# A change to a kernel

A Trainium2 kernel in Tile. Each change is traced through the code before it is run; then its result is given, and at the end why.

## The inputs

From the reference program:

~~~python
kernel_name = 'mk_conv_preact_d1_conv_nchw128_9bf02f'
def setup_inputs(seed: int = 0):
    np.random.seed(seed)
    _w = jnp.asarray
    def _rec_inputs():
        import jax
        import jax.numpy as jnp
        _gk = jax.random.key(seed)
        x = -0.000296 + 1 * jax.random.normal(jax.random.fold_in(_gk, 1), (160, 128, 32, 32), jnp.float32)
        return x
    x = _rec_inputs()
    def _L0_conv_setup():
        import jax, jax.numpy as jnp
        import numpy as np
        N = 5
        IN_CH = 128
        OUT_CH = 128
        K = 3
        STRIDE = 1
        PAD = 1
        RES_DENOS = (3.0, 5.0)
        def _ste_floor(v):
            return v + jax.lax.stop_gradient(jnp.floor(v) - v)
        key = jax.random.key(seed)
        kx, ku = jax.random.split(key)
        D = IN_CH * OUT_CH * K * K
        x = jax.random.normal(kx, (160, IN_CH, 32, 32), dtype=jnp.float32)
        U = jax.random.normal(ku, (N, D), dtype=jnp.float32) * jnp.sqrt(2.0 / D).astype(jnp.float32)
        return {'x': x, 'U': U}
    _L0_conv_all = _L0_conv_setup()
    _L0_conv_in = {k: v for k, v in _L0_conv_all.items() if k in ('U', )}
    del _L0_conv_all
    return {
        "x": x,
        "L0_conv_U": _L0_conv_in["U"],
    }
~~~

## The kernel

This version passes the check below.

~~~python
from contextlib import ExitStack
import concourse.bass as bass
import concourse.tile as tile
from concourse import mybir
from concourse._compat import with_exitstack
from concourse.masks import make_identity
F32 = mybir.dt.float32
I32 = mybir.dt.int32
MM = mybir.dt.float16
ALU = mybir.AluOpType
ACTF = mybir.ActivationFunctionType
AX = mybir.AxisListType
PSUM = bass.MemoryType.PSUM
N_SETS = 5
GROUP = 4
TAPS = 9
ROW = 3
EPS = 1e-5
NB = 2
LAST = 4
LIFT = 2.0**14
LEAST, MOST = 2.0**-10, 0.04
WIDEST = 40.0
class Steps:
    def __init__(self, nc, pool):
        self.nc = nc
        self.pool = pool
        self.s1, self.s2, self.lift = (self.col(tag) for tag in ("s1", "s2", "lift"))
        self.parts1, self.parts2 = (
            tuple(self.col(tag + part) for part in ("r", "n", "nhi", "nlo"))
            for tag in ("s1", "s2")
        )
        self.far = self.col("fari", I32)
    def col(self, tag, dt=F32):
        return self.pool.tile([self.nc.NUM_PARTITIONS, 1], dt, tag=tag, name=tag)
    def from_range(self, extg):
        nc, col = self.nc, self.col
        def divide_exact(tag, q1, a, m):
            q0, rem = col(tag + "q0"), col(tag + "rem")
            yield nc.vector.tensor_scalar_mul(q0, a, 1.0 / m)
            yield nc.vector.scalar_tensor_tensor(rem, q0, -(m - 1.0), a, ALU.mult, ALU.add)
            yield nc.vector.tensor_sub(rem, rem, q0)
            yield nc.vector.scalar_tensor_tensor(q1, rem, 1.0 / m, q0, ALU.mult, ALU.add)
        def parts(out, s):
            r, neg, hi, lo = out
            yield nc.vector.tensor_scalar_mul(neg, s, -1.0)
            yield nc.vector.reciprocal(r, s)
            yield nc.vector.tensor_single_scalar(
                hi.bitcast(I32), neg.bitcast(I32), -4096, op=ALU.bitwise_and
            )
            yield nc.vector.tensor_sub(lo, neg, hi)
        span = col("span")
        yield nc.vector.tensor_reduce(span, extg, AX.X, ALU.add)
        yield from divide_exact("s1", self.s1, span, 3.0)
        yield from parts(self.parts1, self.s1)
        yield from divide_exact("s2", self.s2, self.s1, 5.0)
        yield nc.vector.tensor_scalar_mul(self.lift, self.s2, LIFT)
        yield from parts(self.parts2, self.s2)
        self.span, self.big = span, col("big")
        yield nc.vector.tensor_reduce(self.big, extg, AX.X, ALU.max)
    def choose(self):
        nc, far = self.nc, self.col("far")
        nc.vector.scalar_tensor_tensor(
            far, self.span, WIDEST, self.big, ALU.mult, ALU.is_lt
        )
        for limit, op in ((MOST, ALU.is_gt), (LEAST, ALU.is_lt)):
            nc.vector.scalar_tensor_tensor(far, self.s2, limit, far, op, ALU.max)
        nc.vector.tensor_copy(self.far, far)
    def nearest(self, pool, v, parts, name, dt, by_scalar=False):
        tag = "ns" if by_scalar else "nn"
        n = pool.tile(list(v.shape), dt, tag=tag, name=f"{tag}_{name}")
        engine = self.nc.scalar.mul if by_scalar else self.nc.vector.tensor_scalar_mul
        engine(n, v, parts[0])
        return n
    def floor_div(self, k, v, n, t, below, parts):
        nc = self.nc
        r, _, hi, lo = parts
        yield nc.vector.scalar_tensor_tensor(t, n, hi, v, ALU.mult, ALU.add)
        yield nc.vector.scalar_tensor_tensor(t, n, lo, t, ALU.mult, ALU.add)
        yield nc.vector.scalar_tensor_tensor(t, t, r, n, ALU.mult, ALU.add)
        yield nc.vector.tensor_tensor(below, t, n, ALU.is_lt)
        yield nc.vector.tensor_sub(k, n, below)
    def quantise(self, pool, un, name, dt, by_scalar=False):
        ints = mybir.dt.int16 if dt == MM else I32
        yield (nn := self.nearest(pool, un, self.parts1, name, ints, by_scalar))
        tt, k1, k2, rest = (
            pool.tile(list(un.shape), kind, tag=tag, name=f"{tag}_{name}")
            for tag, kind in (("tt", F32), ("k1", dt), ("k2", dt), ("rest", F32))
        )
        below = pool.tile(list(un.shape), MM, tag="lt", name=f"lt_{name}") if dt == MM else tt
        yield from self.floor_div(k1, un, nn, tt, below, self.parts1)
        yield self.nc.vector.scalar_tensor_tensor(
            rest, k1, self.parts1[1], un, ALU.mult, ALU.add
        )
        yield (nn := self.nearest(pool, rest, self.parts2, name + "_2", ints))
        yield from self.floor_div(k2, rest, nn, tt, below, self.parts2)
        return k1, k2
def run(steps):
    while True:
        try:
            next(steps)
        except StopIteration as end:
            return end.value
def group_mean_matrix(nc, pool):
    P = nc.NUM_PARTITIONS
    gavg = pool.tile([P, P // GROUP, GROUP], F32, tag="gavg", name="gavg")
    nc.gpsimd.memset(gavg, 1.0 / GROUP)
    nc.gpsimd.affine_select(
        out=gavg, in_=gavg, compare_op=ALU.is_ge, fill=0.0, base=0,
        pattern=[[-GROUP, P // GROUP], [0, GROUP]], channel_multiplier=1,
    )
    nc.gpsimd.affine_select(
        out=gavg, in_=gavg, compare_op=ALU.is_ge, fill=0.0, base=GROUP - 1,
        pattern=[[GROUP, P // GROUP], [0, GROUP]], channel_multiplier=-1,
    )
    return gavg.rearrange("p g k -> p (g k)")
class Statistics:
    size = 1024
    def __init__(self, nc, small, psum, gavg, mhalf, nb, scale, name):
        self.nc, self.small, self.psum, self.gavg, self.mhalf = nc, small, psum, gavg, mhalf
        self.nb, self.scale, self.name = nb, scale, name
        self.mv = self.tile("mv", [nb, 2])
    def tile(self, tag, shape):
        return self.small.tile(
            [self.nc.NUM_PARTITIONS, *shape], F32, tag=tag, name=f"{tag}{self.name}"
        )
    def image(self, j, image):
        half = image.shape[1] // 2
        st = self.small.tile(
            [self.nc.NUM_PARTITIONS, 2, 6], F32, tag="st", name=f"st{self.name}_{j}"
        )
        for h in range(2):
            self.nc.vector.bn_stats(st[:, h, :], image[:, h * half : (h + 1) * half])
        both = self.tile("both", [2])
        self.nc.vector.bn_aggr(both, st)
        self.nc.vector.tensor_scalar_mul(self.mv[:, j, 0:1], both[:, 0:1], -1.0)
        self.nc.vector.tensor_scalar_mul(
            self.mv[:, j, 1:2], both[:, 1:2], float(image.shape[1])
        )
    def image_sum(self, j, image, junk):
        self.nc.scalar.activation(
            junk, image, ACTF.Copy, scale=-1.0 / image.shape[1],
            accum_out=self.mv[:, j, 0:1],
        )
    def image_square(self, j, image, junk):
        self.nc.scalar.activation(
            junk, image, ACTF.Square, bias=self.mv[:, j, 0:1],
            accum_out=self.mv[:, j, 1:2],
        )
    def means(self):
        self.pg = self.psum.tile(
            [self.nc.NUM_PARTITIONS, 2, self.nb], F32, tag="pg", name=f"pg{self.name}"
        )
        self.nc.tensor.matmul(
            self.pg[:, 0, :], self.gavg, self.mv[:, :, 0], start=True, stop=True
        )
    def deviations(self):
        nc, mv = self.nc, self.mv
        self.ngm = self.tile("ngm", [self.nb])
        nc.scalar.copy(self.ngm, self.pg[:, 0, :])
        self.dv = self.tile("dv", [self.nb])
        nc.gpsimd.tensor_tensor(self.dv, mv[:, :, 0], self.ngm, ALU.subtract)
        nc.gpsimd.tensor_scalar_mul(self.dv, self.dv, self.size**0.5)
        nc.gpsimd.tensor_tensor(self.dv, self.dv, self.dv, ALU.mult)
        nc.gpsimd.tensor_tensor(self.dv, self.dv, mv[:, :, 1], ALU.add)
    def variances(self):
        self.nc.tensor.matmul(self.pg[:, 1, :], self.gavg, self.dv, start=True, stop=True)
    def deviation(self):
        nc = self.nc
        ve = self.tile("ve", [self.nb])
        nc.scalar.activation(
            ve, self.pg[:, 1, :], ACTF.Copy, scale=1.0 / self.size, bias=EPS
        )
        self.rstd = self.tile("rstd", [self.nb])
        nc.gpsimd.tensor_tensor(self.rstd, ve, self.mhalf[:, : self.nb], ALU.pow)
    def scales(self):
        nc = self.nc
        nc.gpsimd.tensor_scalar_mul(self.rstd, self.rstd, self.scale)
        self.shift = self.tile("shift", [self.nb])
        nc.gpsimd.tensor_tensor(self.shift, self.ngm, self.rstd, ALU.mult)
        self.twice = self.tile("twice", [self.nb])
        nc.gpsimd.tensor_scalar_mul(self.twice, self.ngm, 2.0)
def general_path(tc, keep, steps, x, u, out):
    nc = tc.nc
    IMGS, C, H, W = x.shape
    P = nc.NUM_PARTITIONS
    xv = x.rearrange("(b n) c h w -> n c b (h w)", n=N_SETS)
    ov = out.rearrange("(b n) c h w -> n c b (h w)", n=N_SETS)
    uv = u.rearrange("n (o i k) -> n o i k", o=C, k=TAPS)
    far = nc.values_load(steps.far[0:1, 0:1], min_val=0, max_val=1)
    with tc.If(far > 0), ExitStack() as ctx:
        one = ctx.enter_context(tc.tile_pool(name="g_one", bufs=1))
        psum = ctx.enter_context(tc.tile_pool(name="g_psum", bufs=1, space=PSUM))
        ident = one.tile([P, P], F32, tag="ident", name="g_ident")
        make_identity(nc, ident)
        gavg = group_mean_matrix(nc, one)
        mhalf = one.tile([P, 1], F32, tag="mhalf", name="g_mhalf")
        nc.gpsimd.memset(mhalf, -0.5)
        pad = one.tile([P, H + 2, W + 2], F32, tag="pad", name="g_pad")
        nc.gpsimd.memset(pad, 0.0)
        for n in range(N_SETS):
            un = one.tile([P, C, TAPS], F32, tag="u", name=f"g_u{n}")
            nc.sync.dma_start(un, uv[n])
            wn = one.tile([P, C, TAPS], F32, tag="w", name=f"g_w{n}")
            k1, k2 = run(steps.quantise(one, un, f"g{n}", F32))
            nc.vector.tensor_scalar_mul(wn, k1, steps.s1)
            nc.vector.scalar_tensor_tensor(wn, k2, steps.s2, wn, ALU.mult, ALU.add)
            wt = one.tile([P, TAPS, C], F32, tag="wt", name=f"g_wt{n}")
            for k in range(TAPS):
                pt = psum.tile([P, C], F32, tag="pt", name=f"g_pt{n}_{k}")
                nc.tensor.transpose(pt, wn[:, :, k], ident)
                nc.scalar.copy(wt[:, k, :], pt)
            with tc.For_i(0, IMGS // N_SETS, 1) as b:
                xt = one.tile([P, H * W], F32, tag="xt", name=f"g_xt{n}")
                nc.sync.dma_start(xt, xv[n, :, bass.ds(b, 1), :])
                stats = Statistics(nc, one, psum, gavg, mhalf, 1, 1.0, f"g{n}")
                stats.image(0, xt)
                stats.means()
                stats.deviations()
                stats.variances()
                stats.deviation()
                stats.scales()
                nc.vector.tensor_scalar(
                    pad[:, 1 : H + 1, 1 : W + 1],
                    xt.rearrange("p (h w) -> p h w", w=W),
                    stats.ngm, stats.rstd, ALU.add, ALU.mult,
                )
                pc = psum.tile([P, 2, H * W // 2], F32, tag="pc", name=f"g_pc{n}")
                for tap in range(TAPS):
                    kh, kw = divmod(tap, 3)
                    for h in range(2):
                        r0 = h * (H // 2) + kh
                        nc.tensor.matmul(
                            pc[:, h, :].rearrange("p (h w) -> p h w", w=W),
                            wt[:, tap, :],
                            pad[:, r0 : r0 + H // 2, kw : kw + W],
                            start=(tap == 0),
                            stop=(tap == TAPS - 1),
                        )
                xh = xt.rearrange("p (h f) -> p h f", h=2)
                nc.vector.tensor_add(xh, xh, pc)
                nc.sync.dma_start(ov[n, :, bass.ds(b, 1), :], xt)
class Main:
    STAT_LEAD = 14
    LOAD_LEAD = 20
    STEADY = 7
    BY_VECTOR = (8, 10, 11, 14, 19, 24, 29, 34)
    EARLY = 8
    FIRST = 3
    COLS = (1, 0, 2)
    G, SUM, DIFF, MINUS_G2 = slice(0, 3), 3, 4, 5
    def __init__(self, tc, ctx, keep, x, u, out):
        nc = self.nc = tc.nc
        self.imgs, C, self.H, self.W = x.shape
        P = self.P = nc.NUM_PARTITIONS
        assert C == P and self.H * self.W == 1024
        self.per_set = self.imgs // N_SETS
        self.xv = x.rearrange("(b n) c h w -> n c b (h w)", n=N_SETS)
        self.ov = out.rearrange("(b n) c h w -> n c b (h w)", n=N_SETS)
        self.uv = u.rearrange("n (o i k) -> n o i k", o=C, k=TAPS)
        def pool(name, bufs, **kw):
            return ctx.enter_context(tc.tile_pool(name=name, bufs=bufs, **kw))
        self.const = pool("const", 1)
        self.qpool = pool("quant", 1)
        self.wpool = pool("weights", 2)
        self.upool = pool("u", 1)
        self.xpool = pool("x", 12)
        self.zpool = pool("z", 3)
        self.parts = pool("parts", 5)
        self.rows = pool("rows", 4)
        self.wide = pool("wide", 1)
        self.wide_parts = pool("wide_parts", 2)
        self.evac = pool("evac", 2)
        self.sums = pool("sums", 4)
        self.unread = pool("unread", 1)
        self.small = pool("small", 3)
        self.ps_eo = pool("ps_eo", 2, space=PSUM)
        self.ps_m = pool("ps_m", 1, space=PSUM)
        self.ps_stat = pool("ps_stat", 1, space=PSUM)
        self.ps_tr = pool("ps_tr", 1, space=PSUM)
        self.steps = Steps(nc, keep)
        self.chunks, self.z, self.hi, self.v, self.eo, self.m = {}, {}, {}, {}, {}, {}
        self.sum = {}
        self.wts = {}
        self.columns = []
        cuts = [0, 2, 4, 8, 12, 16, 20, *range(24, self.imgs + 1, 8)]
        self.groups = [range(a, b) for a, b in zip(cuts, cuts[1:])]
        self.group_of = {i: k for k, g in enumerate(self.groups) for i in g}
        self.stats = {}
    def place(self, i):
        return divmod(i, self.per_set)
    def space(self, name):
        return self.xpool.tile([self.P, NB, 1024], F32, tag="xt", name=name)
    def load_set(self, n):
        self.us[n] = self.upool.tile([self.P, self.P, TAPS], F32, tag="u", name=f"u{n}")
        self.nc.sync.dma_start(self.us[n], self.uv[n])
    def load(self, c, single=False):
        xt = self.space(f"xt{c}")
        self.chunks[c] = xt
        n, b = self.place(c * NB)
        if not single:
            self.nc.sync.dma_start(xt, self.xv[n, :, b : b + NB, :])
            return
        for j in range(NB):
            self.nc.sync.dma_start(xt[:, j, :], self.xv[n, :, b + j, :])
    def image(self, i):
        return self.chunks[i // NB][:, i % NB, :]
    def weight_range(self, us):
        nc, P = self.nc, self.P
        pieces = [us[0][:, : P // 2], us[0][:, P // 2 :], *us[1:]]
        ext = self.const.tile([P, 2, len(pieces)], F32, tag="ext", name="ext")
        for k, piece in enumerate(pieces):
            nc.vector.tensor_reduce(ext[:, 0, k : k + 1], piece, AX.XY, ALU.max)
            nc.vector.tensor_reduce(
                ext[:, 1, k : k + 1], piece, AX.XY, ALU.min, negate=True
            )
        ext1 = self.const.tile([P, 2], F32, tag="ext1", name="ext1")
        nc.vector.tensor_reduce(ext1, ext, AX.X, ALU.max)
        return ext1
    def over_partitions(self, ext1, ident):
        nc, P = self.nc, self.P
        rows = self.ps_tr.tile([1, 2, P], F32, tag="pt", name="rows")
        for k in range(2):
            nc.tensor.transpose(rows[:, k, :], ext1[:, k : k + 1], ident)
        top = self.const.tile([1, 2], F32, tag="top", name="top")
        nc.vector.tensor_reduce(top, rows, AX.X, ALU.max)
        spread = self.ps_tr.tile([P, 2], F32, tag="pt", name="spread")
        nc.tensor.matmul(spread, self.ones, top, start=True, stop=True)
        return spread
    def make_column(self, n, col, by_scalar=False):
        nc, P = self.nc, self.P
        un = self.us[n].rearrange("o i (r c) -> o i r c", c=ROW)[:, :, :, col]
        k1, k2 = yield from self.steps.quantise(self.qpool, un, f"{n}_{col}", MM, by_scalar)
        if n == 0:
            parts = ((k1, self.ident5), (k2, self.ident))
            self.keep_column(n, col, self.turn_column(n, col, parts))
        else:
            m = self.qpool.tile([P, P, ROW], MM, tag="m", name=f"m{n}_{col}")
            nc.vector.scalar_tensor_tensor(m, k1, 5.0, k2, ALU.mult, ALU.add)
            self.columns.append((n, col, ((m, self.ident),)))
            yield
    def turn_column(self, n, col, parts):
        nc, P = self.nc, self.P
        pt = self.ps_tr.tile([P, ROW, P], F32, tag="pt", name=f"pt{n}_{col}")
        for k in range(ROW):
            for j, (part, diagonal) in enumerate(parts):
                nc.tensor.matmul(
                    pt[:, k, :], part[:, :, k], diagonal,
                    start=(j == 0), stop=(j == len(parts) - 1),
                )
        return pt
    def keep_column(self, n, col, pt):
        nc, P = self.nc, self.P
        wt = self.wpool.tile([P, 6, P], MM, tag=f"wt{col}", name=f"wt{n}_{col}")
        half = self.qpool.tile([P, ROW, P], MM, tag="half", name=f"half{n}_{col}")
        outer = self.qpool.tile([P, P], MM, tag="outer", name=f"outer{n}_{col}")
        nc.scalar.mul(wt[:, self.G, :], pt, 2.0 / LIFT)
        nc.scalar.mul(half, pt, 1.0 / LIFT)
        nc.gpsimd.tensor_tensor(outer, half[:, 0, :], half[:, 2, :], ALU.add)
        nc.gpsimd.tensor_tensor(wt[:, self.SUM, :], outer, half[:, 1, :], ALU.add)
        nc.gpsimd.tensor_tensor(wt[:, self.DIFF, :], outer, half[:, 1, :], ALU.subtract)
        nc.gpsimd.tensor_scalar_mul(wt[:, self.MINUS_G2, :], wt[:, 2, :], -1.0)
        self.wts[n, col] = wt
    def by_vector(self, i):
        return i in self.BY_VECTOR
    def measure(self, i, stages=(0, 1)):
        k = self.group_of[i]
        g = self.groups[k]
        if k not in self.stats:
            self.stats[k] = Statistics(
                self.nc, self.small, self.ps_stat, self.gavg, self.mhalf, len(g),
                self.steps.lift, k,
            )
        st, j, image = self.stats[k], i - g.start, self.image(i)
        if self.by_vector(i):
            st.image(j, image)
            return
        for s in stages:
            junk = self.unread.tile([self.P, 1024], MM, tag="junk", name=f"junk{i}_{s}")
            (st.image_sum, st.image_square)[s](j, image, junk)
    def normalise(self, i):
        nc = self.nc
        st = self.stats[self.group_of[i]]
        j = i - self.groups[self.group_of[i]].start
        z = self.zpool.tile([self.P, 1024], F32, tag="z", name=f"z{i}")
        nc.scalar.activation(
            z, self.image(i), ACTF.Identity,
            bias=st.shift[:, j : j + 1], scale=st.rstd[:, j : j + 1],
        )
        self.z[i] = z
    def high_part(self, i):
        hi = self.parts.tile([self.P, self.H, self.W], MM, tag="hi", name=f"hi{i}")
        self.nc.scalar.copy(hi.rearrange("p h w -> p (h w)"), self.z[i])
        self.hi[i] = hi
    def combined(self, i):
        return self.STEADY <= i < self.imgs and i % 2 == 1
    def column_of(self, i):
        k = self.group_of[i]
        j = i - self.groups[k].start
        return self.stats[k], slice(j, j + 1)
    def outer_rows(self, i):
        nc, P, H, W = self.nc, self.P, self.H, self.W
        st, j = self.column_of(i)
        v = self.v[i] = self.wide.tile([P, 2048], F32, tag="v", name=f"v{i}")
        x = self.image(i)
        minus, last = st.ngm[:, j], (H - 1) * W
        nc.gpsimd.tensor_scalar(v[:, :W], x[:, W : 2 * W], minus, -1.0, ALU.add, ALU.mult)
        nc.gpsimd.tensor_scalar(
            v[:, last : H * W], x[:, last - W : last], minus, 1.0, ALU.add, ALU.mult
        )
    def combine(self, i):
        nc, H, W = self.nc, self.H, self.W
        st, j = self.column_of(i)
        v, x, last = self.v[i], self.image(i), (H - 1) * W
        nc.vector.tensor_sub(v[:, W:last], x[:, : last - W], x[:, 2 * W :])
        pairs = x.rearrange("p (i a w) -> p a i w", a=2, w=W)
        s, t = (v[:, k : k + 512].rearrange("p (i w) -> p i w", w=W) for k in (1024, 1536))
        nc.vector.scalar_tensor_tensor(
            s, pairs[:, 0], st.twice[:, j], pairs[:, 1], ALU.add, ALU.add
        )
        nc.vector.tensor_sub(t, pairs[:, 1], pairs[:, 0])
    def high_combined(self, i):
        st, j = self.column_of(i)
        vh = self.wide_parts.tile([self.P, 2048], MM, tag="vh", name=f"vh{i}")
        self.nc.scalar.mul(vh, self.v[i], st.rstd[:, j])
        self.hi[i] = vh
    def low_combined(self, i):
        st, j = self.column_of(i)
        vl = self.rows.tile([self.P, 2048], MM, tag="rows", name=f"vl{i}")
        self.nc.vector.scalar_tensor_tensor(
            vl, self.v[i], st.rstd[:, j], self.hi[i], ALU.mult, ALU.subtract
        )
        self.v[i] = vl
    def low_part(self, i):
        lo = self.los[i % len(self.los)]
        self.nc.vector.tensor_sub(
            lo[:, 1 : self.H + 1, :].rearrange("p h w -> p (h w)"),
            self.z.pop(i),
            self.hi[i].rearrange("p h w -> p (h w)"),
        )
        return lo
    def combinations(self, i):
        nc, P, H, W = self.nc, self.P, self.H, self.W
        lo = self.los[i % len(self.los)]
        rows = self.v[i] = self.rows.tile([P, 2048], MM, tag="rows", name=f"rows{i}")
        d, st = self.halves(rows)
        yield nc.vector.tensor_sub(d, lo[:, 0:H, :], lo[:, 2 : H + 2, :])
        pairs = lo[:, 1 : H + 1, :].rearrange("p (i a) w -> p a i w", a=2)
        yield nc.vector.tensor_add(st[:, 0], pairs[:, 0], pairs[:, 1])
        yield nc.vector.tensor_sub(st[:, 1], pairs[:, 1], pairs[:, 0])
    def halves(self, v):
        return (
            v[:, :1024].rearrange("p (h w) -> p h w", w=self.W),
            v[:, 1024:].rearrange("p (a i w) -> p a i w", a=2, w=self.W),
        )
    def taps(self, i, part, col, target, last, halves=(0, 1)):
        nc, H, W = self.nc, self.H, self.W
        tile, top = part
        n, _ = self.place(i)
        dw = col - 1
        c0, c1 = max(0, -dw), W - max(0, dw)
        for k in (1, 0, 2):
            for h in halves:
                h0 = h * (H // 2)
                r0, r1 = max(h0, 1 - k), min(h0 + H // 2, H + 1 - k)
                s0 = r0 + k - 1 + top
                nc.tensor.matmul(
                    target[:, h, r0 - h0 : r1 - h0, c0:c1],
                    self.wts[n, col][:, k, :],
                    tile[:, s0 : s0 + r1 - r0, c0 + dw : c1 + dw],
                    start=(i < self.FIRST and col == self.COLS[0] and k == 1 and top == 0),
                    stop=(last and k == 2),
                    skip_group_check=True,
                )
    def banks(self, pool, tag, i):
        return pool.tile([self.P, 2, self.H // 2, self.W], F32, tag=tag, name=f"{tag}{i}")
    def warm_up(self, count):
        zeros = self.los[3].rearrange("p h w -> p (h w)")
        if "warm" not in self.m:
            self.m["warm"] = self.banks(self.ps_m, "m", "warm")
        for _ in range(count):
            self.nc.tensor.matmul(
                self.m["warm"][:, 0].rearrange("p i w -> p (i w)"), zeros[:, :128],
                zeros[:, :512], start=True, stop=True,
            )
    def direct_hi(self, i, col):
        if i not in self.eo:
            self.eo[i] = self.banks(*((self.ps_eo, "eo") if i < 2 else (self.ps_m, "m")), i)
        self.taps(i, (self.hi[i], 0), col, self.eo[i], False)
    def direct_lo(self, i, col):
        lo = self.los[i % len(self.los)]
        self.taps(i, (lo, 1), col, self.eo[i], col == self.COLS[-1])
    def product(self, target, i, kind, source, col, start, stop):
        n, _ = self.place(i)
        dw = col - 1
        c0, c1 = max(0, -dw), self.W - max(0, dw)
        self.nc.tensor.matmul(
            target[:, :, c0:c1],
            self.wts[n, col][:, kind, :],
            source[:, :, c0 + dw : c1 + dw],
            start=start,
            stop=stop,
            skip_group_check=True,
        )
    def both(self, i):
        return [self.halves(v) for v in ([self.hi[i]] if self.combined(i) else []) + [self.v[i]]]
    def sums_of_pairs(self, i):
        m = self.m[i] = self.banks(self.ps_m, "m", i)
        both = self.both(i)
        for a, kind in enumerate((self.SUM, self.DIFF)):
            for col in self.COLS:
                for j, (_, st) in enumerate(both):
                    self.product(
                        m[:, a], i, kind, st[:, a], col,
                        col == self.COLS[0] and j == 0,
                        col == self.COLS[-1] and j == len(both) - 1,
                    )
    def conv(self, i, on_the_way):
        if self.FIRST < i < self.imgs - 1:
            self.sums_of_pairs(i + 1)
        for halves in ((0,), (1,)) if i == self.imgs - 1 else ((0, 1),):
            for col in self.COLS:
                if col == self.COLS[2] and i == self.FIRST:
                    self.sums_of_pairs(i + 1)
                if col != self.COLS[0] and halves[-1] == 1:
                    on_the_way(col)
                self.rest_of_column(i, col, halves)
        del self.v[i]
    def rest_of_column(self, i, col, halves):
        eo, both = self.eo[i], self.both(i)
        if not self.combined(i):
            self.taps(i, (self.hi[i], 0), col, eo, False, halves)
        for a, kind in enumerate((0, self.MINUS_G2)):
            for j, (d, _) in enumerate(both):
                for h in halves:
                    rows = slice(h * 16 + a, h * 16 + 16, 2)
                    to = eo[:, h].rearrange("p (i a) w -> p a i w", a=2)[:, a]
                    self.product(
                        to, i, kind, d[:, rows, :], col, False,
                        col == self.COLS[-1] and a == 1 and j == len(both) - 1,
                    )
    def leave(self, i):
        m2 = self.evac.tile([self.P, self.H // 2, self.W], F32, tag="m2", name=f"m2_{i}")
        self.nc.scalar.copy(m2, self.m[i][:, 1])
        self.m[i] = self.m[i], m2
    def pairs(self, i, between=lambda: None):
        nc = self.nc
        m, m2 = self.m.pop(i)
        eo = self.eo[i] = self.banks(self.ps_eo, "eo", i)
        rows = eo.rearrange("p h (i a) w -> p (h i) a w", a=2)
        nc.vector.tensor_add(rows[:, :, 0], m[:, 0], m2)
        between()
        nc.vector.tensor_sub(rows[:, :, 1], m[:, 0], m2)
    def by_hand(self, i):
        return i < self.FIRST or i >= self.imgs - LAST
    def residual(self, i):
        nc = self.nc
        eo = self.eo.pop(i).rearrange("p h r w -> p (h r w)")
        del self.hi[i]
        n, b = self.place(i)
        if not self.by_hand(i):
            self.sum[i] = self.sums.tile([self.P, 1024], F32, tag="sum", name=f"sum{i}")
            nc.scalar.mul(self.sum[i], eo, 0.5)
            return
        xj = self.image(i)
        halves = [slice(0, 512), slice(512, 1024)] if i == self.imgs - 1 else [slice(0, 1024)]
        for h in halves:
            nc.vector.scalar_tensor_tensor(
                xj[:, h], eo[:, h], 0.5, xj[:, h], ALU.mult, ALU.add
            )
            if i >= self.imgs - LAST:
                nc.sync.dma_start(self.ov[n, :, b, h], xj[:, h])
    def accumulate(self, i):
        if i in self.sum:
            self.nc.gpsimd.dma_start(self.image(i), self.sum.pop(i), accum_op=ALU.add)
    def store(self, i):
        if 0 <= i < self.imgs - LAST and i % NB == NB - 1:
            n, b = self.place(i)
            self.nc.sync.dma_start(
                self.ov[n, :, b - NB + 1 : b + 1, :], self.chunks[i // NB]
            )
    def run(self):
        nc, P = self.nc, self.P
        self.us = {}
        for n in range(N_SETS):
            if n == 0:
                un = self.upool.tile([P, P, TAPS], F32, tag="u", name="u0")
            else:
                un = self.space(f"range{n}").rearrange("p j e -> p (j e)")[:, : P * TAPS]
                un = un.rearrange("p (i k) -> p i k", k=TAPS)
            half = P // 2 if n == 0 else P
            for c in range(0, P, half):
                nc.sync.dma_start(un[:, c : c + half], self.uv[n][:, c : c + half])
            self.us[n] = un
        for c in range(6):
            self.load(c, single=c < 2)
        warm = self.const.tile([P, 1], F32, tag="warm", name="warm")
        nc.vector.memset(warm, 0.0)
        nc.scalar.copy(warm, warm)
        ident = self.const.tile([P, P], F32, tag="ident", name="ident")
        make_identity(nc, ident)
        self.ident = self.const.tile([P, P], MM, tag="ident16", name="ident16")
        nc.gpsimd.tensor_copy(self.ident, ident)
        self.ident5 = self.const.tile([P, P], MM, tag="ident5", name="ident5")
        nc.gpsimd.tensor_scalar_mul(self.ident5, ident, 5.0)
        self.gavg = group_mean_matrix(nc, self.const)
        self.mhalf = self.const.tile([P, 8], F32, tag="mhalf", name="mhalf")
        nc.gpsimd.memset(self.mhalf, -0.5)
        self.los = []
        for k in range(4):
            lo = self.const.tile([P, self.H + 2, self.W], MM, tag=f"lo{k}", name=f"lo{k}")
            nc.gpsimd.memset(lo, 0.0)
            self.los.append(lo)
        self.ones = self.const.tile([1, P], F32, tag="ones", name="ones")
        nc.vector.memset(self.ones, 1.0)
        spread = self.over_partitions(self.weight_range(list(self.us.values())), ident)
        def take(steps, count):
            for _ in range(count):
                next(steps, None)
        def measure(stage, *images):
            for i in images:
                self.measure(i, (stage,))
        def parts(i):
            self.normalise(i)
            self.high_part(i)
        chain = self.steps.from_range(spread)
        first, second, third = (
            self.make_column(0, col, by_scalar=col != self.COLS[0]) for col in self.COLS
        )
        for ahead in (8, 1, 1, 1, 1, 1, 3, 1, 1, 1):
            take(chain, ahead)
            take(first, 1)
        run(chain)
        measure(0, 0, 1)
        measure(1, 0, 1)
        self.stats[0].means()
        self.stats[0].deviations()
        measure(0, 2, 3)
        self.stats[0].variances()
        self.stats[0].deviation()
        take(second, 1)
        measure(1, 2)
        self.stats[0].scales()
        measure(1, 3)
        self.stats[1].means()
        self.stats[1].deviations()
        self.warm_up(14)
        parts(0)
        self.stats[1].variances()
        self.stats[1].deviation()
        self.stats[1].scales()
        self.normalise(1)
        run(first)
        self.warm_up(7)
        self.high_part(1)
        parts(2)
        take(second, 2)
        self.low_part(0)
        take(second, 2)
        self.low_part(1)
        take(second, 2)
        self.low_part(2)
        for i in range(self.FIRST):
            self.direct_hi(i, self.COLS[0])
        for i in range(self.FIRST):
            self.direct_lo(i, self.COLS[0])
        measure(0, 4, 5)
        take(third, 1)
        measure(1, 4)
        run(second)
        measure(1, 5)
        parts(3)
        measure(0, 6, 7)
        measure(1, 6, 7)
        for i in range(self.FIRST):
            self.direct_hi(i, self.COLS[1])
            if i == self.FIRST - 1:
                run(third)
            self.direct_lo(i, self.COLS[1])
        self.stats[2].means()
        self.stats[2].deviations()
        self.low_part(3)
        run(self.combinations(3))
        self.steps.choose()
        ready, middle, measured, loaded = [], [], self.EARLY, 6
        later, turned = iter(()), []
        for i in range(self.imgs):
            n, b = self.place(i)
            def on_the_way(col):
                if col == self.COLS[1]:
                    for st in ready:
                        st.means()
                    for *column, parts in self.columns:
                        turned.append((column, self.turn_column(*column, parts)))
                    self.columns.clear()
                if col == self.COLS[2]:
                    for st in middle:
                        st.variances()
            if i < self.FIRST:
                if i == self.FIRST - 1:
                    self.sums_of_pairs(self.FIRST)
                j = (i - 1) % self.FIRST
                self.direct_hi(j, self.COLS[2])
                self.direct_lo(j, self.COLS[2])
                if i == 0:
                    self.stats[2].variances()
                    self.stats[2].deviation()
                    self.stats[2].scales()
                for col in self.COLS:
                    on_the_way(col)
            else:
                j = i - 1
                self.conv(i, on_the_way)
            ahead = i + min(10 + i // 4, self.STAT_LEAD + 1)
            to_measure = range(measured, min(self.imgs, ahead))
            measured += len(to_measure)
            if n + 1 < N_SETS:
                if b == (2 if n == 0 else 0):
                    self.load_set(n + 1)
                if b == (4 if n == 0 else 2):
                    later = (s for col in self.COLS for s in self.make_column(n + 1, col))
            by_scalar = [k for k in to_measure if not self.by_vector(k)]
            by_vector = [k for k in to_measure if self.by_vector(k)]
            if i < self.FIRST:
                if i == 0:
                    measure(0, 8, 9, 10)
                    self.normalise(4)
                    self.high_part(4)
                if i == 2:
                    self.leave(3)
                    self.normalise(5)
                    measure(1, 9)
                    self.high_part(5)
                    self.pairs(3)
                    self.low_part(4)
                    run(self.combinations(4))
                self.residual(j)
                if i == 1:
                    measure(0, 11)
            else:
                rows = iter(())
                if self.combined(i + 2):
                    self.low_combined(i + 2)
                elif i + 2 < self.imgs:
                    self.low_part(i + 2)
                    take(later, 1)
                    rows = self.combinations(i + 2)
                    take(rows, 2)
                if i > self.FIRST and self.by_hand(j):
                    self.residual(j)
                for k in by_scalar:
                    self.measure(k, (0,))
                if i > self.FIRST and not self.by_hand(j):
                    self.residual(j)
                    self.accumulate(j)
                if self.combined(i + 4):
                    self.outer_rows(i + 4)
                part = i + 3 < self.imgs and not self.combined(i + 3)
                if i + 1 < self.imgs:
                    self.leave(i + 1)
                if part:
                    self.normalise(i + 3)
                    self.high_part(i + 3)
                if self.combined(i + 3):
                    self.high_combined(i + 3)
                for k in by_scalar:
                    self.measure(k, (1,))
            for st in middle:
                st.deviation()
                st.scales()
            for st in ready:
                st.deviations()
            for column, pt in turned:
                self.keep_column(*column, pt)
            turned = []
            if i >= self.FIRST:
                if i + 1 < self.imgs:
                    self.pairs(i + 1, lambda: take(rows if i % 2 == 0 else later, 1))
                run(rows)
                if self.combined(i + 4):
                    self.combine(i + 4)
                else:
                    take(later, 1)
                if b == self.per_set - 4:
                    run(later)
            middle, ready = ready, []
            if i >= self.FIRST:
                measure(0, *by_vector)
            for k in to_measure:
                group = self.group_of[k]
                if k + 1 == self.groups[group].stop:
                    ready.append(self.stats[group])
            self.store(i - 2)
            while loaded * NB < min(self.imgs, i + self.LOAD_LEAD):
                self.load(loaded)
                loaded += 1
        self.residual(self.imgs - 1)
@with_exitstack
def preact_conv_kernel(
    ctx: ExitStack,
    tc: tile.TileContext,
    x: bass.AP,
    u: bass.AP,
    out: bass.AP,
):
    keep = ctx.enter_context(tc.tile_pool(name="keep", bufs=1))
    with ExitStack() as main_ctx, tc.manual_schedule():
        main = Main(tc, main_ctx, keep, x, u, out)
        main.run()
    general_path(tc, keep, main.steps, x, u, out)
_INS = ["x", "L0_conv_U"]
_OUTS = [((160, 128, 32, 32), "float32")]
def kernel(**inputs):
    import numpy as _np
    import concourse.bacc as _bacc
    import concourse.tile as _tile
    from concourse import mybir as _mybir
    from concourse.bass_utils import run_bass_kernel_spmd as _run
    nc = _bacc.Bacc("TRN2", target_bir_lowering=False, num_devices=1)
    arrays, args = {}, []
    for name in _INS:
        a = _np.ascontiguousarray(inputs[name])
        arrays[f"in_{name}_dram"] = a
        args.append(nc.dram_tensor(f"in_{name}_dram", a.shape, _mybir.dt.from_np(a.dtype), kind="ExternalInput").ap())
    for i, (shape, dtype) in enumerate(_OUTS):
        dt = _mybir.dt.from_np(_np.dtype(dtype))
        args.append(nc.dram_tensor(f"out_{i}_dram", shape, dt, kind="ExternalOutput").ap())
    with _tile.TileContext(nc) as tc:
        preact_conv_kernel(tc, *args)
    r = _run(nc, [arrays], core_ids=[0])
    got = tuple(r.results[0][f"out_{i}_dram"] for i in range(len(_OUTS)))
    return got[0]
~~~

## The check

Each version is built for the chip and then run in the instruction-level simulator with its race detector on. The run must end, and the outputs must be finite and agree with the reference within bounds. A version can fail by a data race, a semaphore race, a deadlock, NaN or inf, wrong values, a read of memory that it has not written, or a refusal by the build. The simulator fills memory that was never written with NaN and refuses most reads of bytes that still belong to an earlier tile. Tile gives a tile its slot at its first write; tiles of one tag take their slots in the order in which the code first writes them, while other ready work may be reordered; a deadlock over slots is found when the kernel is built.

## Change 1, to the kernel above

~~~diff
--- before.py
+++ after.py
@@ -242,9 +242,10 @@
                 nc.sync.dma_start(ov[n, :, bass.ds(b, 1), :], xt)
 class Main:
     STAT_LEAD = 14
-    LOAD_LEAD = 20
+    LOAD_LEAD = 18
     STEADY = 7
     BY_VECTOR = (8, 10, 11, 14, 19, 24, 29, 34)
+    THIRDS = 146
     EARLY = 8
     FIRST = 3
     COLS = (1, 0, 2)
@@ -264,14 +265,14 @@
         self.qpool = pool("quant", 1)
         self.wpool = pool("weights", 2)
         self.upool = pool("u", 1)
-        self.xpool = pool("x", 12)
+        self.xpool = pool("x", 11)
         self.zpool = pool("z", 3)
         self.parts = pool("parts", 5)
         self.rows = pool("rows", 4)
-        self.wide = pool("wide", 1)
-        self.wide_parts = pool("wide_parts", 2)
+        self.wide = pool("wide", 2)
+        self.wide_parts = pool("wide_parts", 3)
         self.evac = pool("evac", 2)
-        self.sums = pool("sums", 4)
+        self.sums = pool("sums", 3)
         self.unread = pool("unread", 1)
         self.small = pool("small", 3)
         self.ps_eo = pool("ps_eo", 2, space=PSUM)
@@ -279,7 +280,8 @@
         self.ps_stat = pool("ps_stat", 1, space=PSUM)
         self.ps_tr = pool("ps_tr", 1, space=PSUM)
         self.steps = Steps(nc, keep)
-        self.chunks, self.z, self.hi, self.v, self.eo, self.m = {}, {}, {}, {}, {}, {}
+        self.pair = self.ps_m.tile([P, 2, self.H // 2, self.W], F32, tag="m", name="m")
+        self.chunks, self.z, self.hi, self.v, self.eo, self.m2 = {}, {}, {}, {}, {}, {}
         self.sum = {}
         self.wts = {}
         self.columns = []
@@ -393,7 +395,9 @@
         self.nc.scalar.copy(hi.rearrange("p h w -> p (h w)"), self.z[i])
         self.hi[i] = hi
     def combined(self, i):
-        return self.STEADY <= i < self.imgs and i % 2 == 1
+        if i < self.STEADY or i >= self.imgs:
+            return False
+        return i % 2 == 1 if i < self.THIRDS else i % 3 != 1
     def column_of(self, i):
         k = self.group_of[i]
         j = i - self.groups[k].start
@@ -472,20 +476,18 @@
                     stop=(last and k == 2),
                     skip_group_check=True,
                 )
-    def banks(self, pool, tag, i):
-        return pool.tile([self.P, 2, self.H // 2, self.W], F32, tag=tag, name=f"{tag}{i}")
+    def bank_pair(self, i):
+        return self.ps_eo.tile([self.P, 2, self.H // 2, self.W], F32, tag="eo", name=f"eo{i}")
     def warm_up(self, count):
         zeros = self.los[3].rearrange("p h w -> p (h w)")
-        if "warm" not in self.m:
-            self.m["warm"] = self.banks(self.ps_m, "m", "warm")
         for _ in range(count):
             self.nc.tensor.matmul(
-                self.m["warm"][:, 0].rearrange("p i w -> p (i w)"), zeros[:, :128],
+                self.pair[:, 0].rearrange("p i w -> p (i w)"), zeros[:, :128],
                 zeros[:, :512], start=True, stop=True,
             )
     def direct_hi(self, i, col):
         if i not in self.eo:
-            self.eo[i] = self.banks(*((self.ps_eo, "eo") if i < 2 else (self.ps_m, "m")), i)
+            self.eo[i] = self.bank_pair(i) if i < 2 else self.pair
         self.taps(i, (self.hi[i], 0), col, self.eo[i], False)
     def direct_lo(self, i, col):
         lo = self.los[i % len(self.los)]
@@ -505,9 +507,9 @@
     def both(self, i):
         return [self.halves(v) for v in ([self.hi[i]] if self.combined(i) else []) + [self.v[i]]]
     def sums_of_pairs(self, i):
-        m = self.m[i] = self.banks(self.ps_m, "m", i)
+        m = self.pair
         both = self.both(i)
-        for a, kind in enumerate((self.SUM, self.DIFF)):
+        for a, kind in ((1, self.DIFF), (0, self.SUM)):
             for col in self.COLS:
                 for j, (_, st) in enumerate(both):
                     self.product(
@@ -541,16 +543,16 @@
                     )
     def leave(self, i):
         m2 = self.evac.tile([self.P, self.H // 2, self.W], F32, tag="m2", name=f"m2_{i}")
-        self.nc.scalar.copy(m2, self.m[i][:, 1])
-        self.m[i] = self.m[i], m2
+        self.nc.scalar.copy(m2, self.pair[:, 1])
+        self.m2[i] = m2
     def pairs(self, i, between=lambda: None):
         nc = self.nc
-        m, m2 = self.m.pop(i)
-        eo = self.eo[i] = self.banks(self.ps_eo, "eo", i)
+        m1, m2 = self.pair[:, 0], self.m2.pop(i)
+        eo = self.eo[i] = self.bank_pair(i)
         rows = eo.rearrange("p h (i a) w -> p (h i) a w", a=2)
-        nc.vector.tensor_add(rows[:, :, 0], m[:, 0], m2)
+        nc.vector.tensor_add(rows[:, :, 0], m1, m2)
         between()
-        nc.vector.tensor_sub(rows[:, :, 1], m[:, 0], m2)
+        nc.vector.tensor_sub(rows[:, :, 1], m1, m2)
     def by_hand(self, i):
         return i < self.FIRST or i >= self.imgs - LAST
     def residual(self, i):
~~~

### Trace

1. The hunks in order.
- `LOAD_LEAD` 20 to 18; new constant `THIRDS = 146`.
- Pools: `x` 12 to 11, `wide` 1 to 2, `wide_parts` 2 to 3, `sums` 4 to 3.
- One persistent PSUM tile `self.pair` (tag `m`, 2 banks) replaces the per-image `m` tiles; dict `m2` replaces `m`.
- `combined`: from image 146 on, `i % 3 != 1` replaces `i % 2 == 1`.
- `bank_pair` always uses `ps_eo`; `warm_up` and image 2 write `self.pair`.
- `sums_of_pairs` writes bank 1 (`DIFF`) first, then bank 0 (`SUM`).
- `leave` and `pairs` read `self.pair`.

2. SBUF bytes per partition. `x` loses one 8192-byte slot, `wide` gains 8192 (2048 fp32), `wide_parts` gains 4096 (2048 fp16), `sums` loses 4096. The net change is 0. PSUM keeps 4 + 2 + 1 + 1 = 8 banks.

3. Are 11 `xt` slots enough? The prologue takes `range1` to `range4` and chunks 0 to 5, 10 tiles. At the end of trip i, chunks are loaded while `loaded * NB < i + 18`. Trip 0 loads 6, 7, 8. Chunk 6 takes the free slot, and 7 and 8 take slots of `range` tiles, whose last reads are in `weight_range`. Chunk 9 (trip 1) and chunk 10 (trip 3) take the other two. Chunk 11 comes at trip 5, and chunk 0 was released by `self.store(i - 2)` at trip 3. In general chunk c is loaded at trip 2c−17 and chunk c−11 is stored at trip 2c−19. Chunk 79 is loaded at trip 141, after the store of chunk 68 at trip 139, so no load waits on later work.

4. Is an image measured before its chunk exists? `ahead` is at most i + 15, so trip i measures up to image i + 14. Loads through trip i−1 cover images below i + 17. The lookup `self.chunks[i // NB]` succeeds on every trip.

5. `sums` with 3 slots. `residual(j)` writes `sum{j}` and `accumulate(j)` follows at once with its only read. A fourth tile waits for a DMA issued three trips earlier, which depends on nothing later.

6. Program order on `self.pair`, now that one tile carries every use.
- The `warm_up` matmuls write bank 0 and nothing reads them.
- Image 2 accumulates in both banks; trip 0 (j = 2) finishes it, and `self.residual(j)` reads it on VectorE.
- Trip 2 calls `sums_of_pairs(3)`, then `leave(3)` and `pairs(3)`.
- Trip 3 calls `sums_of_pairs(4)` inside `conv`, then `leave(4)` and `pairs(4)`.
- Trip i > 3 repeats this for i + 1, up to trip 158.

Each write is traced after the reads of the previous image. Tile records read and write dependencies per tile access, so the overwrite waits for `copy(m2, self.pair[:, 1])` and `tensor_sub(rows[:, :, 1], m1, m2)`. In `leave` and `pairs` ScalarE reads bank 1 and VectorE bank 0, each a full 2 KiB.

7. Written-bits. The Trainium skill, "PSUM — Partial Sum Buffer", states that a first matmul clears the bits of the whole bank that holds its output, and only that bank. For image 2, `start=(i < self.FIRST and col == self.COLS[0] and k == 1 and top == 0)` holds for h = 0 and h = 1, with column 1 and k = 1 covering all 16×32 elements. This overwrites the warm-up zeros. In `sums_of_pairs`, `col == self.COLS[0] and j == 0` starts each bank with a full-width write. Swapping the bank order leaves the pairing (1, `DIFF`, `st[:, 1]`) and (0, `SUM`, `st[:, 0]`) intact.

8. The `eo` banks are seeded by VectorE and accumulated with `start` False. `bank_pair` allocates the same sequence as before: 0, 1, 3, 4 and on. Images 0 and 1 write every element of all four banks by matmul, which sets the bits, and no later `start=True` touches `ps_eo`. Accumulation onto the seed holds.

9. New pattern. 145 is odd and combined. 146 (mod 3 = 2) and 147 (0) are combined, 148 is not. Then 149 and 150, 152 and 153, 155 and 156, 158 and 159 are combined; 151, 154 and 157 are not. The run 145, 146, 147 is the longest. A combined image k has `outer_rows` and `combine` at trip k−4, `high_combined` at k−3, `low_combined` at k−2, `sums_of_pairs` at k−1, `conv` at k.

10. Tag `v`, 2 slots. `v{k}` is first written at trip k−4 and last read by `low_combined` at the top of trip k−2. `v147` is written at trip 143, where `self.low_combined(i + 2)` for 145 is traced before `self.outer_rows(i + 4)`. So `v145` has finished its reads and only `v146` is live. The dict entry `self.v[i] = vl` is keyed per image and is not disturbed.

11. Tag `vh`, 3 slots. `vh{k}` lives from trip k−3 to `conv(k)`. `vh147` at trip 144 joins `vh145` and `vh146`; 144 is not combined, so three are live. `vh149` is written at trip 146, after `conv(145)` and `conv(146)`. `vh150` at trip 147 follows `conv(147)`. Three slots suffice. Tag `rows` gets one tile per image at trip k−2, three live of four.

12. Do statistics exist one trip earlier for even images? `outer_rows(k)` needs `ngm` and `combine(k)` needs `twice` at trip k−4. New group starts at 144 and 152; 144 is not combined, 152 is. Group 152–159 ends with image 159 measured at trip 145, `deviations` at 146, `scales` at 147. `outer_rows(152)` runs at trip 148, after both. With `small` at 3 slots, this group reuses the slots of group 128–135, long finished.

13. Does the row count survive? `lambda: take(rows if i % 2 == 0 else later, 1)` assumed odd combined images, but `run(rows)` follows directly and drains any remainder before `sums_of_pairs(i + 2)` next trip. `later` is spent at `b == self.per_set - 4` of set 3, before trip 146. `los[i % 4]` serves 148, 151, 154, 157 in slots 0, 3, 2, 1, with border rows still zero.

14. The tail. Images 156 to 159 are added by hand into `xj`. For 158, the last read of x by `combine` is at trip 154 and `residual(158)` is at trip 159. `combine` uses `self.image(i)` for either parity, and the formulas in `outer_rows` do not depend on it. `both(i)` and `rest_of_column` test the same `combined`, so `self.hi[i]` has the expected shape for each image.

15. Weighing. No step found a fault. The riskiest new access is the overwrite of `self.pair` bank 1 by `sums_of_pairs(i + 1)` while VectorE may still read bank 0 for the previous image. The banks differ, the bank 1 write follows `nc.scalar.copy(m2, self.pair[:, 1])`, and the bank 0 write follows the `tensor_sub` in `pairs`. The slot counts of steps 10 and 11 are exact but sufficient. The version is expected to pass.

Verdict before the run: it passes the check (chance of passing: 85 in 100).

### Result

The version passed the check. It also gave the right result on a Trainium2 chip.

## Why change 1 passed

A near version deadlocked:

~~~text
DeadlockException: Deadlock detected!
Tile v146_9767 (needed by I-9768, InstTensorScalarPtr from kernel.py::411) is waiting for a slot of tag 'v' of pool 'wide' (bufs=1); all of that tag's slots are held by v145_9698.
If the tiles on a line above must be live at the same time, raise bufs= for their tag or give some of them another tag.
  line 830, in kernel: with _tile.TileContext(nc) as tc:
~~~

From that version to this one:

~~~diff
--- before.py
+++ after.py
@@ -243,5 +243,5 @@
 class Main:
     STAT_LEAD = 14
-    LOAD_LEAD = 20
+    LOAD_LEAD = 18
     STEADY = 7
     BY_VECTOR = (8, 10, 11, 14, 19, 24, 29, 34)
@@ -266,12 +266,12 @@
         self.wpool = pool("weights", 2)
         self.upool = pool("u", 1)
-        self.xpool = pool("x", 12)
+        self.xpool = pool("x", 11)
         self.zpool = pool("z", 3)
         self.parts = pool("parts", 5)
         self.rows = pool("rows", 4)
-        self.wide = pool("wide", 1)
-        self.wide_parts = pool("wide_parts", 2)
+        self.wide = pool("wide", 2)
+        self.wide_parts = pool("wide_parts", 3)
         self.evac = pool("evac", 2)
-        self.sums = pool("sums", 4)
+        self.sums = pool("sums", 3)
         self.unread = pool("unread", 1)
         self.small = pool("small", 3)
~~~

The weakest place is tag `v` once `i % 3 != 1` makes neighbouring images combined. `v145` is first written by `outer_rows` at trip 141 and last read by `low_combined` at the top of trip 143. `v146` is first written at trip 142, so both are live. `pool("wide", 2)` gives the second slot. `v147` (trip 143) is written after `self.low_combined(i + 2)` for 145 and takes that slot.

The near version had `pool("wide", 1)`, and its message names the pair: `v146_9767` waits for the slot that `v145_9698` holds. I-9768 is likely the first `tensor_scalar` in `outer_rows`. The likely cycle is on VectorE: `combine(146)` needs `v146` and is written ahead of `low_combined(145)`, the read that frees `v145`. The deadlock was found at build, so no program reached a chip.

The rule comes from the message: tiles of one tag that must be live together need that many `bufs`. The original kernel passed with one slot because only odd images were combined: the last read of `v{k}` came earlier in the trip that first wrote `v{k+2}`.

`wide_parts` 3 covers `vh145` to `vh147` at trip 144; two slots beside `wide` 2 is not run. The smaller `x` and `sums` pay for both: −8192 + 8192 + 4096 − 4096 = 0 bytes.

The trace in hindsight. The forecast was right. Steps 9 and 10 decided it: the run 145, 146, 147 leaves two `v` tiles live against two slots.

Step 11 is false in one count: "three live of four" for tag `rows`. Counted as for `vh`, the tile of image k is written after `conv(k-2)`, so two are live.

Step 15 ranked the overwrite of `self.pair` as the riskiest access; the near version failed on the `v` slot count. Steps 6 and 15 rested on Tile's ordering within one persistent tile, whose lines are not printed; the race detector found nothing, and the chip run gave the right result. "Exact" in step 15 is shown for `v`, not run for `vh`, and false for `rows`, which has four slots for two live tiles.

To carry over. When a change alters which loop trips allocate a tile of a tag, list the trip of first write and of last read for each tile around the densest run, and compare the live count with `bufs`. Check whether the freeing read is written after work on the same engine that needs the new tile.
